# A change to a kernel

A Trainium2 kernel in raw Bass. Each change is traced through the code before it is run; then its result is given, and at the end why.

## The inputs

The reference program's inputs, by name, type and shape:

~~~text
x: float32 [4, 256, 128]
ctx_1024: float32 [4, 256, 128]
g_xattn: float32 [1]
g_ffn: float32 [1]
L0_xattn_wq: float32 [128, 128]
L0_xattn_bq: float32 [128]
L0_xattn_wk: float32 [128, 128]
L0_xattn_bk: float32 [128]
L0_xattn_wv: float32 [128, 128]
L0_xattn_bv: float32 [128]
L0_xattn_wo: float32 [128, 128]
L0_xattn_bo: float32 [128]
L0_xattn_pos_bias: float32 [256, 256]
L0_xattn_gamma: float32 [128]
L0_xattn_beta: float32 [128]
L0_xattn_w1: float32 [128, 512]
L0_xattn_b1: float32 [512]
L0_xattn_w2: float32 [512, 128]
L0_xattn_b2: float32 [128]
L0_ffn_w12: float32 [8, 512, 128]
L0_ffn_w3: float32 [8, 128, 256]
L0_ffn_gate_w: float32 [8, 128]
~~~

## The kernel

This version passes the check below. Parts that the changes do not touch are left out, as marked.

~~~python
from contextlib import ExitStack
import concourse.bass as bass
from concourse import mybir
from concourse.alu_op_type import AluOpType as ALU
F32 = mybir.dt.float32
F32R = mybir.dt.float32r
U32 = mybir.dt.uint32
ACT = mybir.ActivationFunctionType
AX = mybir.AxisListType
P = 128
B, T, D = 4, 256, 128
N = B * T
TILES = N // P
TPB = T // P
HID = 512
HCH = HID // P
E = 8
EH = 256
# ... lines 19 to 21 left out
HALVES = 2
HALF = N // HALVES
HT = TILES // HALVES
# ... lines 25 to 73 stand in the diff
    timed = [(at, name, i) for name, ats in STEP_AT.items() for i, at in enumerate(ats)]
    timed += [(at, name, None) for name, at in WEIGHTS_AT.items()]
    for name, ats in (("weights high", HI_AT), ("weights low", LO_AT), ("unit in", IN_AT), ("hidden", HID_AT),
                      ("hidden split", SPLIT_AT), ("unit out", OUT_AT), ("expert sum", SUM_AT)):
        timed += [(at, name, i) for i, at in enumerate(ats)]
    return [(name, i) for _, name, i in sorted(timed, key=lambda t: t[0])]
STEPS = steps()
MAIN = [0, 2, 4, 5]
AUX = [1, 3, 4, 5]
# ... lines 83 to 93 stand in the diff
def build(nc, x_in, ctx_in, ident_in, cols_in, rows_in, pos_in, wa_in, w1_in, w2_in, gate_in, experts_in, out):
    with ExitStack() as stack:
        def sb(name, shape, dt=F32):
            return stack.enter_context(nc.sbuf_tensor(name, shape, dt))
        def sem(name):
            return stack.enter_context(nc.semaphore(name))
        x = sb("x", [P, TILES, D])
        cx = sb("cx", [P, TILES, D])
        ident = sb("ident", [P, P])
        cols = sb("cols", [P, N_COLS])
        rows = sb("rows", [P, N_ROWS, D])
        pos = sb("pos", [P, TPB, T])
        gate = sb("gate", [P, E])
        raw = sb("raw", [P, RAW_SLOTS, EXPERT_COLS])
        wa, w1, w2 = sb("wa", [P, 4, D]), sb("w1", [P, HID]), sb("w2", [P, HCH, D])
        ewT = sb("ewT", [P, TPB, T])
        ex_hi, ex_lo = sb("ex_hi", [P, E, EXPERT_COLS], F32R), sb("ex_lo", [P, E, EXPERT_COLS], F32R)
        wmax, wneg = sb("wmax", [P, TPB]), sb("wneg", [P, TPB])
        st = sb("st", [P, 4, TILES, 6])
        mv = sb("mv", [P, 4, TILES, 2])
# ... lines 114 to 126 stand in the diff
        n1 = sb("n1", [P, B, TPB, D])
        aT = sb("aT", [P, B, T])
# ... lines 129 to 135 stand in the diff
        topi = sb("topi", [P, HT, 8], U32)
        topf = sb("topf", [P, HT, 2])
        gap, tgap = sb("gap", [P, HT]), sb("tgap", [P, HT])
        pw = sb("pw", [P, 2, HT])
        chosen = sb("chosen", [P, 2, HT, E])
        probs = sb("probs", [P, HT, E])
        pT = sb("pT", [E, HALF])
        pall = sb("pall", [P, E, HALF])
        p_dram = nc.dram_tensor("p_dram", (HALVES, E, HALF), F32, kind="Internal").ap()
# ... lines 145 to 147 left out
        acc = sb("acc", [P, N])
        bank = [stack.enter_context(nc.psum_tensor(f"bank{i}", [P, 512], F32)) for i in range(8)]
        ld_x = [sem(f"ld_x{b}") for b in range(B)]
        ld_cx = [sem(f"ld_cx{h}") for h in range(HALVES)]
        ld_ident, ld_cols, ld_rows = sem("ld_ident"), sem("ld_cols"), sem("ld_rows")
        ld_pos, ld_gate, ld_wa, ld_w1, ld_w2 = sem("ld_pos"), sem("ld_gate"), sem("ld_wa"), sem("ld_w1"), sem("ld_w2")
        ld_raw = [sem(f"ld_raw{s}") for s in range(RAW_SLOTS)]
        p_out, out_done = sem("p_out"), sem("out_done")
        p_back = [sem(f"p_back{e}") for e in range(E)]
# ... lines 157 to 170 stand in the diff
        xf_done, xfTlo_done = sem("xf_done"), sem("xfTlo_done")
        sc_done, top_done, topi_done, topf_done = sem("sc_done"), sem("top_done"), sem("topi_done"), sem("topf_done")
        gap_done, pw_done, is_done, chosen_done = sem("gap_done"), sem("pw_done"), sem("is_done"), sem("chosen_done")
        probs_done, pT_done = sem("probs_done"), sem("pT_done")
        last_lo_done = sem("last_lo_done")
# ... lines 176 to 188 stand in the diff
        h1_ready, h2_ready, y_ready = sem("h1_ready"), sem("h2_ready"), sem("y_ready")
        def parts(u):
            return (slice(0, T), slice(T, HALF)) if u == UNITS - 1 else (slice(0, HALF),)
        def y_bank(v, part):
            return bank[H1_BANK[(UNITS - ECH) % 2] if part else Y_BANK[v % 2]]
        def tok(b):
            return slice(TPB * b, TPB * b + TPB)
        def f32(ap):
            return ap.bitcast(F32)
        block = stack.enter_context(nc.Block())
        @block.sync
        def _(sp):
            sp.dma_start(x[:, tok(0), :], x_in[:, tok(0), :]).then_inc(ld_x[0], 16)
            sp.dma_start(x[:, tok(1), :], x_in[:, tok(1), :]).then_inc(ld_x[1], 16)
            sp.dma_start(cx[:, 0:HT, :], ctx_in[:, 0:HT, :]).then_inc(ld_cx[0], 16)
            sp.dma_start(wa[:, :, :], wa_in).then_inc(ld_wa, 16)
            for b in (2, 3):
                sp.dma_start(x[:, tok(b), :], x_in[:, tok(b), :]).then_inc(ld_x[b], 16)
            sp.dma_start(cx[:, HT:TILES, :], ctx_in[:, HT:TILES, :]).then_inc(ld_cx[1], 16)
            sp.dma_start(w1[:, :], w1_in).then_inc(ld_w1, 16)
            sp.dma_start(w2[:, :, :], w2_in).then_inc(ld_w2, 16)
            for e in range(E):
# ... lines 211 to 213 left out
            for h in range(HALVES):
# ... lines 215 to 217 left out
                for e in range(E):
# ... lines 219 to 221 left out
            sp.wait_ge(acc_done, E * HALVES)
            sp.dma_start(out[:, HALF:HALF + T], acc[:, HALF:HALF + T]).then_inc(out_done, 16)
            sp.wait_ge(acc_done, E * HALVES + 1)
            sp.dma_start(out[:, HALF + T:N], acc[:, HALF + T:N]).then_inc(out_done, 16)
            sp.wait_ge(out_done, 16 * 3)
        @block.gpsimd
        def _(pool):
            def inv_std(norm, b):
                pool.wait_ge(ve_done[norm], b + 1)
                pool.tensor_tensor(rstd[:, norm, tok(b)], ve[:, norm, tok(b)], mhalf[:, :],
                                   ALU.pow).then_inc(rstd_done[norm], 1)
            def split_low(e, part):
                cut = (slice(0, 2 * EH), slice(2 * EH, EXPERT_COLS))[part]
                pool.wait_ge(whi_done, e + 1)
                pool.tensor_tensor(ex_lo[:, e, cut], raw[:, e % RAW_SLOTS, cut], f32(ex_hi[:, e, cut]),
                                   ALU.subtract).then_inc(wlo_done, 1)
            def x_with_beta(b):
                pool.wait_ge(pre_done, 2)
                pool.wait_ge(xn_done, TPB * (b + 1))
# ... lines 241 to 261 stand in the diff
                if u >= HID_SLOTS:
                    pool.wait_ge(y_ready, u - HID_SLOTS + 1)
                pool.tensor_tensor(hid_lo[:, s, :], hid[:, s, :], f32(hid_hi[:, s, :]),
                                   ALU.subtract).then_inc(hidlo_done, 1)
            pool.memset(mhalf[:, :], -0.5).then_inc(half_set, 1)
            pool.wait_ge(half_set, 1)
# ... lines 268 to 279 stand in the diff
                    inv_std(2, i)
                if step == "x1":
                    inv_std(3, i)
                if step == "weights low":
# ... lines 284 to 286 left out
                if step == "band":
# ... lines 288 to 297 left out
                if step == "exp":
                    pool.wait_ge(ld_rows, 16)
                    pool.wait_ge(gates_done, 2)
                    pool.tensor_scalar(tgamma[:, :], rows[:, R_GAMMA, :], tx[:, 0:1], None,
# ... lines 302 to 309 stand in the diff
            def stats(norm, b, src):
                for i in range(TPB):
                    t = TPB * b + i
                    dve.bn_stats(st[:, norm, t, :], src[:, i, :]).then_inc(st_done[norm], 1)
                for i in range(TPB):
                    t = TPB * b + i
                    dve.wait_ge(st_done[norm], t + 1)
                    dve.bn_aggr(mv[:, norm, t, :], st[:, norm, t, :]).then_inc(mv_done[norm], 1)
                dve.wait_ge(mv_done[norm], TPB * (b + 1))
                dve.tensor_scalar(ve[:, norm, tok(b)], mv[:, norm, tok(b), 1], EPS, None,
                                  ALU.add).then_inc(ve_done[norm], 1)
# ... lines 321 to 324 left out
            def shift_of(norm, b):
                dve.wait_ge(rstd_done[norm], b + 1)
                dve.scalar_tensor_tensor(out=shift[:, norm, tok(b)], in0=mv[:, norm, tok(b), 0], scalar=-1.0,
                                         in1=rstd[:, norm, tok(b)], op0=ALU.mult,
                                         op1=ALU.mult).then_inc(shift_done[norm], 1)
            def ln_x_plus_ctx(b):
                dve.wait_ge(rstd_done[0], b + 1)
                for i in range(TPB):
                    t = TPB * b + i
                    dve.tensor_scalar(emb[:, t, :], x[:, t, :], mean(0, t), inv(0, t),
                                      ALU.subtract, ALU.mult).then_inc(xn_done, 1)
                if b % 2 == 0:
                    dve.wait_ge(ld_cx[b // 2], 16)
                dve.wait_ge(xn_done, TPB * (b + 1))
                dve.tensor_tensor(emb[:, tok(b), :], emb[:, tok(b), :], cx[:, tok(b), :],
# ... lines 340 to 352 stand in the diff
                                         scalar=cols[:, C_BV:C_BV + 1], in1=ekT[:, b, :],
                                         op0=ALU.add, op1=ALU.mult).then_inc(ekv_done, 1)
            def aft_out(b):
                dve.wait_ge(aft_ready, b + 1)
                dve.scalar_tensor_tensor(out=y[:, b, :], in0=eq[:, b, :], scalar=1.0, in1=bank[MAIN[b]][:, T:2 * T],
                                         op0=ALU.add, op1=ALU.mult).then_inc(den_done, 1)
                dve.wait_ge(den_done, b + 1)
                for i in range(TPB):
                    cut = slice(P * i, P * i + P)
                    dve.reciprocal(y[:, b, cut], y[:, b, cut]).then_inc(rden_done, 1)
                    dve.wait_ge(rden_done, TPB * b + i + 1)
                    dve.tensor_tensor(y[:, b, cut], y[:, b, cut], bank[MAIN[b]][:, cut], ALU.mult).then_inc(y_done, 1)
            def tiles_in(psum):
                return psum[:, 0:T].rearrange("p (i d) -> p i d", i=TPB)
            def centred_z2_times_gamma(b):
                dve.wait_ge(mv_done[2], TPB * (b + 1))
                if b == 0:
# ... lines 370 to 376 stand in the diff
                dve.wait_ge(rstd_done[2], b + 1)
                dve.wait_ge(xtb_done, b + 1)
                for i in range(TPB):
                    t = TPB * b + i
                    dve.wait_ge(n2g_done, t + 1)
                    dve.scalar_tensor_tensor(out=x[:, t, :], in0=ab[:, b, i, :], scalar=inv(2, t),
                                             in1=x[:, t, :], op0=ALU.mult, op1=ALU.add).then_inc(x1_done, 1)
                dve.wait_ge(x1_done, TPB * (b + 1))
# ... lines 385 to 392 stand in the diff
                dve.tensor_copy(sc[:, :, :], bank[SCORE_BANK[h]][:, 0:HT * E].rearrange("p (t e) -> p t e", e=E)) \
                   .then_inc(sc_done, 1)
                dve.wait_ge(sc_done, h + 1)
                for t in range(HT):
                    dve.max(top[:, t, :], sc[:, t, :]).then_inc(top_done, 1)
                for t in range(HT):
                    dve.wait_ge(top_done, HT * h + t + 1)
                    dve.max_index(topi[:, t, :], top[:, t, :], sc[:, t, :]).then_inc(topi_done, 1)
                dve.tensor_tensor(gap[:, :], top[:, :, 0], top[:, :, 1], ALU.subtract).then_inc(gap_done, 1)
# ... lines 402 to 404 left out
                for k in range(2):
                    dve.tensor_tensor(chosen[:, k, :, :],
                                      cols[:, C_IOTA:C_IOTA + E].unsqueeze(1).broadcast_to([P, HT, E]),
                                      topf[:, :, k:k + 1].broadcast_to([P, HT, E]),
                                      ALU.is_equal).then_inc(is_done, 1)
            def route(h):
                dve.wait_ge(tgap_done, h + 1)
                for k, slope in ((0, halftf), (1, neghalftf)):
                    dve.tensor_scalar(pw[:, k, :], tgap[:, :], slope[:, 0:1], halftf[:, 0:1],
                                      ALU.mult, ALU.add).then_inc(pw_done, 1)
                for k in range(2):
                    dve.wait_ge(is_done, 2 * h + k + 1)
                    dve.wait_ge(pw_done, 2 * h + k + 1)
                    dve.tensor_tensor(chosen[:, k, :, :], chosen[:, k, :, :],
                                      pw[:, k, :].unsqueeze(2).broadcast_to([P, HT, E]),
                                      ALU.mult).then_inc(chosen_done, 1)
                dve.wait_ge(chosen_done, 2 * (h + 1))
                dve.tensor_tensor(probs[:, :, :], chosen[:, 0, :, :], chosen[:, 1, :, :],
                                  ALU.add).then_inc(probs_done, 1)
            def copy_pT(h):
# ... lines 425 to 427 left out
                dve.tensor_copy(pT[:, :], bank[PT_BANK[h]][0:E, :]).then_inc(pT_done, 1)
            def hidden(u):
                dve.wait_ge(h2_ready, u + 1)
                for i, cut in enumerate(parts(u)):
                    dve.wait_ge(silu_done, u + i + 1)
                    dve.tensor_tensor(hid[:, u % HID_SLOTS, cut], hid[:, u % HID_SLOTS, cut],
                                      bank[H2_BANK[u % 2]][:, cut], ALU.mult).then_inc(hid_done, 1)
            def last_hidden_low():
                s = (UNITS - 1) % HID_SLOTS
                for i, cut in enumerate(parts(UNITS - 1)):
                    dve.wait_ge(hidhi_done, UNITS + i)
                    dve.tensor_tensor(hid_lo[:, s, cut], hid[:, s, cut], f32(hid_hi[:, s, cut]),
                                      ALU.subtract).then_inc(last_lo_done, 1)
            def add_expert(v):
                h, e = divmod(v, E)
                dve.wait_ge(p_back[e], 16 * (h + 1))
                for i, cut in enumerate(parts(ECH * v + ECH - 1)):
                    dve.wait_ge(y_ready, ECH * (v + 1) + i)
                    dve.tensor_tensor(pall[:, e, cut], pall[:, e, cut], y_bank(v, i)[:, cut],
                                      ALU.mult).then_inc(yp_done, 1)
                    if e == 0:
                        dve.wait_ge(x1T_done, 2 * (h + 1))
# ... lines 450 to 452 left out
                    tokens = slice(HALF * h + cut.start, HALF * h + cut.stop)
                    dve.tensor_tensor(acc[:, tokens], acc[:, tokens], pall[:, e, cut], ALU.add).then_inc(acc_done, 1)
            for step, i in STEPS:
                if step == "x stats":
                    dve.wait_ge(ld_x[i], 16)
                    stats(0, i, x[:, tok(i), :])
                if step == "emb":
                    ln_x_plus_ctx(i)
                if step == "key maximum":
                    key_max(i)
                if step == "ekv":
                    key_times_value(i)
                if step == "y":
# ... lines 466 to 485 stand in the diff
                    gated_x1(i)
                if step == "xf":
# ... lines 488 to 493 stand in the diff
                    route(i)
                if step == "probs transposed":
# ... lines 496 to 502 left out
                if step == "exp":
                    for r in range(TPB):
                        dve.wait_ge(band_done, TPB + r + 1)
                        dve.tensor_reduce(wmax[:, r:r + 1], pos[:, r, :], AX.X, ALU.max).then_inc(wmax_done, 1)
                    dve.wait_ge(wmax_done, TPB)
                    dve.tensor_scalar(wneg[:, :], wmax[:, :], -1.0, None, ALU.mult).then_inc(wneg_done, 1)
                    dve.wait_ge(ld_cols, 16)
                    dve.tensor_scalar(negbq[:, :], cols[:, C_BQ:C_BQ + 1], -1.0, None, ALU.mult).then_inc(consts_done, 1)
                    dve.wait_ge(gates_done, 2)
                    dve.tensor_scalar(halftf[:, :], tf[:, :], 0.5, None, ALU.mult).then_inc(consts_done, 1)
                    dve.tensor_scalar(neghalftf[:, :], tf[:, :], -0.5, None, ALU.mult).then_inc(consts_done, 1)
        @block.scalar
        def _(act):
            act.dma_start(ident[:, :], ident_in).then_inc(ld_ident, 16)
            act.dma_start(cols[:, :], cols_in).then_inc(ld_cols, 16)
            act.dma_start(pos[:, :, :], pos_in).then_inc(ld_pos, 16)
            act.dma_start(rows[:, :, :], rows_in).then_inc(ld_rows, 16)
            act.dma_start(gate[:, :], gate_in).then_inc(ld_gate, 16)
            def copy(dst, src):
                return act.activation(dst, src, ACT.Copy)
            def split_high(e):
                act.wait_ge(ld_raw[e % RAW_SLOTS], 16 * (e // RAW_SLOTS + 1))
                copy(ex_hi[:, e, :], raw[:, e % RAW_SLOTS, :]).then_inc(whi_done, 1)
            def normalize(norm, b, dst, src, done):
                act.wait_ge(shift_done[norm], b + 1)
                for i in range(TPB):
                    t = TPB * b + i
                    act.activation(dst(i), src(i), ACT.Identity, bias=shift[:, norm, t:t + 1],
                                   scale=rstd[:, norm, t:t + 1]).then_inc(done, 1)
# ... lines 532 to 537 stand in the diff
                               bias=kbias[:, b:b + 1]).then_inc(ek_done, 1)
            def exp_query(b):
                if b == 0:
                    act.wait_ge(consts_done, 1)
                act.wait_ge(q_ready, b + 1)
                act.activation(eq[:, b, :], bank[MAIN[b]][:, 0:T], ACT.Exp, bias=negbq[:, 0:1],
                               scale=-1.0).then_inc(eq_done, 1)
            def copy_kv(b):
                act.wait_ge(kvT_ready, b + 1)
                copy(kv[:, b, :, :, :].rearrange("p i k d -> p (i k d)"),
                     bank[AUX[b]][:, :]).then_inc(kv_done, 1)
            def a_transposed(b):
                act.wait_ge(n1T_ready, b + 1)
                act.activation(aT[:, b, :], bank[MAIN[b]][:, T:2 * T], ACT.Identity, bias=cols[:, C_BETA:C_BETA + 1],
                               scale=cols[:, C_GAMMA:C_GAMMA + 1]).then_inc(aT_done, 1)
            def relu(b, s):
                act.wait_ge(ff1_ready[b], s + 1)
                for c in range(2):
                    act.activation(hr[:, b, 2 * s + c, :], bank[[AUX, MAIN][s][b]][:, T * c:T * c + T], ACT.Relu,
# ... lines 557 to 565 stand in the diff
                    act.wait_ge(hidlo_done, u - HID_SLOTS + 1)
                for cut in parts(u):
                    act.activation(hid[:, u % HID_SLOTS, cut], bank[H1_BANK[u % 2]][:, cut],
                                   ACT.Silu).then_inc(silu_done, 1)
            def hidden_high(u):
                if u >= HID_SLOTS:
                    act.wait_ge(y_ready, u - HID_SLOTS + 1)
                for i, cut in enumerate(parts(u)):
                    act.wait_ge(hid_done, u + i + 1)
# ... lines 575 to 585 stand in the diff
                    exp_query(i)
                if step == "ek and ekv transposed":
                    copy_kv(i)
                if step == "a":
                    a_transposed(i)
                if step == "feed forward 0":
                    relu(i, 0)
                if step == "feed forward 1":
                    relu(i, 1)
                if step == "xf transposed":
                    xfT_high(i)
                if step == "top 2":
                    act.wait_ge(gap_done, i + 1)
                    act.activation(tgap[:, :], gap[:, :], ACT.Tanh, scale=0.5).then_inc(tgap_done, 1)
# ... lines 600 to 605 left out
                if step == "band":
                    act.wait_ge(ld_cols, 16)
                    act.activation(tx[:, :], cols[:, C_GX:C_GX + 1], ACT.Tanh).then_inc(gates_done, 1)
                    act.activation(tf[:, :], cols[:, C_GF:C_GF + 1], ACT.Tanh).then_inc(gates_done, 1)
                if step == "exp":
                    act.wait_ge(wneg_done, 1)
                    for r in range(TPB):
                        act.activation(pos[:, r, :], pos[:, r, :], ACT.Exp, bias=wneg[:, r:r + 1]).then_inc(ew_done, 1)
                if step == "ew":
                    act.wait_ge(ewT_ready, 1)
                    copy(ewT[:, :, :].rearrange("p i t -> p (i t)"), bank[EW_BANK][:, :]).then_inc(ewT_done, 1)
            act.wait_ge(acc_done, E)
            act.dma_start(out[:, 0:HALF], acc[:, 0:HALF]).then_inc(out_done, 16)
        @block.tensor
        def _(pe):
            def product(dst, w_hi, w_lo, m_hi, m_lo, first=True, last=True):
                pe.matmul(dst, w_hi, m_hi, start=first, stop=False)
                pe.matmul(dst, w_hi, m_lo, start=False, stop=False)
                return pe.matmul(dst, w_lo, m_hi, start=False, stop=last)
            def transpose_emb(b):
                pe.wait_ge(emb_done, b + 1)
                for i in range(TPB):
                    mm = pe.transpose(bank[MAIN[b]][:, P * i:P * i + P], emb[:, TPB * b + i, :], ident[:, :])
                mm.then_inc(embT_ready, 1)
            def project(dst, w, b):
                return pe.matmul(dst, wa[:, w, :], embT[:, b, :], start=True, stop=True)
            def keys_values(b):
                if b == 0:
                    pe.wait_ge(ld_wa, 16)
                pe.wait_ge(embT_done, b + 1)
                project(bank[AUX[b]][:, 0:T], WK, b)
                project(bank[AUX[b]][:, T:2 * T], WV, b).then_inc(kv_ready, 1)
            def queries(b):
                if AUX[b] == MAIN[b]:
                    pe.wait_ge(ekv_done, b + 1)
                project(bank[MAIN[b]][:, 0:T], WQ, b).then_inc(q_ready, 1)
            def kvT(b):
                pe.wait_ge(ekv_done, b + 1)
                if AUX[b] == MAIN[b]:
                    pe.wait_ge(eq_done, b + 1)
                for i in range(TPB):
                    for k, src in enumerate((ekvT, ekT)):
                        mm = pe.transpose(bank[AUX[b]][:, P * (2 * i + k):P * (2 * i + k + 1)],
                                          src[:, b, P * i:P * i + P], ident[:, :])
                mm.then_inc(kvT_ready, 1)
            def aft(b):
# ... lines 652 to 655 left out
                for k in (1, 0):
                    for i in range(TPB):
                        mm = pe.matmul(bank[MAIN[b]][:, T * k:T * k + T], kv[:, b, i, k, :], ewT[:, i, :],
# ... lines 659 to 668 stand in the diff
                for i in range(TPB):
                    mm = pe.transpose(bank[MAIN[b]][:, T + P * i:T + P * i + P], n1[:, b, i, :], ident[:, :])
                mm.then_inc(n1T_ready, 1)
            def ff1(b, s):
                if s == 0:
                    if b == 0:
                        pe.wait_ge(ld_w1, 16)
                    pe.wait_ge(aT_done, b + 1)
                elif AUX[b] == MAIN[b]:
                    pe.wait_ge(hr_done[b], HCH // 2)
                for c in range(2):
                    cut = slice(P * (2 * s + c), P * (2 * s + c) + P)
                    mm = pe.matmul(bank[[AUX, MAIN][s][b]][:, T * c:T * c + T], w1[:, cut], aT[:, b, :],
                                   start=True, stop=True)
                mm.then_inc(ff1_ready[b], 1)
            def ff2(b):
# ... lines 685 to 694 stand in the diff
                for i in range(TPB):
                    pe.transpose(bank[AUX[b]][:, T + P * i:T + P * i + P], x[:, TPB * b + i, :], ident[:, :])
                for i in range(TPB):
                    mm = pe.transpose(bank[MAIN[b]][:, P * i:P * i + P], xf[:, b, i, :], ident[:, :])
# ... lines 699 to 712 stand in the diff
                for t in range(HT):
                    mm = pe.transpose(bank[PT_BANK[h]][0:E, P * t:P * t + P], probs[:, t, :], ident[:, :])
                mm.then_inc(pT_ready, 1)
            def expert_in(u):
                h, e, c = u // UPH, u % UPH // ECH, u % ECH
                pe.wait_ge(wlo_done, 2 * e + 1)
                pe.wait_ge(xfTlo_done, 2 * (h + 1))
                pe.wait_ge(x1T_done, 2 * (h + 1))
                tokens = slice(HALF * h, HALF * h + HALF)
                for part, (banks, freed, ready) in enumerate(((H1_BANK, silu_done, h1_ready),
# ... lines 723 to 725 left out
                    cut = slice(EH * part + P * c, EH * part + P * c + P)
                    product(bank[banks[u % 2]][:, :], ex_hi[:, e, cut], ex_lo[:, e, cut],
                            xfT_hi[:, tokens], xfT_lo[:, tokens]).then_inc(ready, 1)
            def expert_out(u):
# ... lines 730 to 735 left out
                cut = slice(2 * EH + D * c, 2 * EH + D * c + D)
                if u < UNITS - 1:
                    pe.wait_ge(hidlo_done, u + 1)
                for i, tokens in enumerate(parts(u + ECH - 1 - c)):
                    if u == UNITS - 1:
                        pe.wait_ge(last_lo_done, i + 1)
                    mm = product(y_bank(v, i)[:, tokens], ex_hi[:, e, cut], ex_lo[:, e, cut],
                                 hid_hi[:, u % HID_SLOTS, tokens], hid_lo[:, u % HID_SLOTS, tokens],
                                 first=(c == 0), last=(c == ECH - 1))
                    if u == UNITS - 1 or i + 1 == len(parts(u + ECH - 1 - c)):
                        mm.then_inc(y_ready, 1)
# ... lines 747 to 750 left out
            for step, i in STEPS:
# ... lines 752 to 771 left out
                if step == "xf transposed":
                    xf_x1_T(i)
                if step == "scores":
                    scores(i)
                if step == "probs transposed":
# ... lines 777 to 781 left out
                if step == "exp":
                    pe.wait_ge(ew_done, TPB)
                    for k in range(TPB):
                        for r in range(TPB):
                            mm = pe.transpose(bank[EW_BANK][:, T * k + P * r:T * k + P * r + P],
                                              pos[:, r, P * k:P * k + P], ident[:, :])
                    mm.then_inc(ewT_ready, 1)
def kernel(**inputs):
    import numpy as np
# ... lines 791 to 793 left out
    g = {k: np.asarray(v) for k, v in inputs.items()}
    a = {k[len("L0_xattn_"):]: v for k, v in g.items() if k.startswith("L0_xattn_")}
    f = {k[len("L0_ffn_"):]: v for k, v in g.items() if k.startswith("L0_ffn_")}
    def token_rows(v):
        return v.reshape(TILES, P, D).transpose(1, 0, 2)
# ... lines 799 to 807 stand in the diff
        "x_in": token_rows(g["x"]),
        "ctx_in": token_rows(g["ctx_1024"]),
        "ident_in": np.eye(P, dtype=np.float32),
        "cols_in": cols,
        "rows_in": rows,
        "pos_in": a["pos_bias"].reshape(TPB, P, T).transpose(1, 0, 2),
        "wa_in": np.stack([a[n] for n in ("wq", "wk", "wv", "wo")], axis=1),
        "w1_in": a["w1"],
        "w2_in": a["w2"].reshape(HCH, P, D).transpose(1, 0, 2),
# ... lines 817 to 820 left out
    feeds = {k: np.ascontiguousarray(v) for k, v in feeds.items()}
    aps = [nc.dram_tensor(k, v.shape, mb.dt.from_np(v.dtype), kind="ExternalInput").ap() for k, v in feeds.items()]
    out = nc.dram_tensor("out", (P, N), mb.dt.float32, kind="ExternalOutput").ap()
    build(nc, *aps, out)
    done = run_bass_kernel_spmd(nc, [feeds], core_ids=[0])
    return done.results[0]["out"].T.reshape(B, T, D)
~~~

## The check

Each version is built for the chip and then run in the instruction-level simulator with its race detector on. The run must end, and the outputs must be finite and agree with the reference within bounds. A version can fail by a data race, a semaphore race, a deadlock, NaN or inf, wrong values, a read of memory that it has not written, or a refusal by the build. The simulator fills memory that was never written with NaN and refuses most reads of bytes that still belong to an earlier tile. The race detector takes semaphore waits and drains, with what follows from them, as order. Queue order serves between TensorE's matmuls and transposes, except in the row-tile case below; on another engine it does not order a compute instruction's write after an earlier compute instruction's read, whatever the distance. It also counts as data races, when nothing orders them, two engines on one PSUM bank and 32-partition quadrant, reads included; two matmuls from different row tiles of one tiling mode into one bank and quadrant; and two Pool instructions in which different Q7 cores both read or both write the same 16 partitions, the cores being counted from each operand's start partition. A wait on an engine's compute instruction covers its earlier compute instructions. Most reads of SBUF or PSUM bytes last written under another tensor's name are refused, padding included.

## Change 1, to the kernel above

~~~diff
--- before.py
+++ after.py
@@ -25,49 +25,49 @@
 UPH = E * ECH
 UNITS = HALVES * UPH
 STEP_AT = {
-    "x stats": (0, 1, 11, 17),
-    "emb": (2, 5, 19, 27),
-    "emb transposed": (4, 6, 24, 35),
-    "keys and values": (7, 8, 30, 40),
-    "key maximum": (10, 16, 31, 50),
-    "query": (12, 21, 46, 58),
-    "emb + bo": (37, 42, 45, 72),
-    "x + beta": (38, 44, 57, 85),
-    "ekv": (13, 25, 33, 55),
-    "ek and ekv transposed": (15, 29, 48, 62),
-    "aft": (22, 32, 52, 66),
-    "y": (28, 49, 68, 70),
-    "attention": (39, 51, 75, 81),
-    "z1 stats": (54, 60, 76, 82),
-    "n1": (59, 69, 78, 89),
-    "a": (65, 77, 86, 92),
-    "a + b2": (61, 73, 90, 112),
-    "feed forward 0": (71, 83, 95, 99),
-    "feed forward 1": (74, 84, 100, 108),
-    "feed forward 2": (79, 91, 105, 115),
-    "z2 stats": (87, 94, 109, 122),
-    "z2 times gamma": (88, 97, 116, 132),
-    "x1": (93, 102, 120, 139),
-    "xf": (96, 104, 138, 151),
-    "xf transposed": (101, 107, 152, 166),
-    "xf low": (106, 114, 163, 168),
-    "scores": (111, 174),
-    "top 2": (118, 188),
-    "route": (134, 193),
-    "probs transposed": (140, 215),
+    "x stats": (0, 2, 9, 12),
+    "emb transposed": (1, 3, 17, 20),
+    "emb": (5, 6, 14, 21),
+    "keys and values": (7, 8, 24, 25),
+    "emb + bo": (10, 13, 27, 56),
+    "query": (15, 16, 47, 48),
+    "key maximum": (26, 28, 36, 38),
+    "ek and ekv transposed": (30, 41, 50, 51),
+    "x + beta": (32, 85, 90, 134),
+    "ekv": (35, 37, 42, 43),
+    "aft": (46, 49, 53, 64),
+    "attention": (52, 58, 72, 76),
+    "y": (59, 60, 68, 77),
+    "z1 stats": (61, 62, 78, 81),
+    "n1": (63, 65, 79, 82),
+    "a": (66, 67, 83, 88),
+    "feed forward 0": (69, 70, 92, 94),
+    "feed forward 1": (71, 75, 96, 97),
+    "a + b2": (73, 74, 84, 104),
+    "feed forward 2": (80, 86, 107, 113),
+    "z2 stats": (89, 93, 103, 109),
+    "z2 times gamma": (91, 95, 108, 119),
+    "x1": (98, 100, 118, 138),
+    "xf": (101, 102, 151, 154),
+    "xf low": (105, 106, 171, 179),
+    "xf transposed": (110, 111, 173, 181),
+    "scores": (122, 199),
+    "top 2": (128, 196),
+    "route": (129, 208),
+    "probs transposed": (133, 226),
 }
-WEIGHTS_AT = {"band": 3, "exp": 9, "ew": 14}
-HI_AT = [18, 23, 26, 41, 64, 67, 113, 124]
-LO_AT = [20, 34, 36, 43, 47, 53, 56, 63, 80, 98, 103, 110, 117, 129, 133, 172]
-IN_AT = ([119, 121, 127, 128, 141, 144, 148, 155, 157, 167, 177, 179, 181, 183, 192, 198]
-         + [205, 207, 209, 213, 222, 227, 230, 231, 235, 238, 242, 246, 251, 264, 268, 270])
-HID_AT = ([123, 125, 135, 136, 142, 145, 150, 158, 162, 176, 178, 182, 187, 189, 200, 201]
-          + [208, 211, 218, 219, 225, 229, 233, 237, 240, 244, 248, 254, 262, 265, 273, 274])
-SPLIT_AT = ([126, 130, 137, 143, 147, 149, 160, 165, 169, 180, 185, 186, 195, 196, 203, 206]
-            + [214, 217, 224, 226, 234, 236, 245, 247, 253, 257, 259, 260, 269, 272, 276, 278])
-OUT_AT = ([131, 146, 154, 156, 159, 164, 171, 173, 184, 190, 191, 197, 199, 202, 210, 216]
-          + [221, 223, 228, 232, 241, 249, 250, 252, 256, 261, 266, 267, 275, 277, 279, 281])
-SUM_AT = [153, 161, 170, 175, 194, 204, 212, 220, 239, 243, 255, 258, 263, 271, 280, 282]
+WEIGHTS_AT = {"band": 4, "exp": 11, "ew": 29, "gate low": 112}
+HI_AT = [31, 44, 45, 54, 55, 57, 144, 163]
+LO_AT = [18, 19, 22, 23, 33, 34, 39, 40, 87, 99, 139, 152, 153, 158, 172, 197]
+IN_AT = [114, 115, 116, 123, 126, 145, 147, 148, 156, 157, 175, 184, 186, 191, 194, 195, 198, 204, 205, 209,
+         222, 231, 232, 233, 243, 244, 245, 251, 253, 255, 265, 276]
+HID_AT = [117, 121, 124, 131, 132, 140, 141, 143, 160, 165, 166, 174, 177, 178, 183, 193, 202, 203, 213, 219,
+          223, 227, 228, 234, 235, 240, 249, 259, 261, 262, 269, 275]
+SPLIT_AT = [120, 127, 135, 136, 137, 142, 149, 150, 162, 168, 169, 188, 190, 192, 210, 212, 214, 216, 221, 224,
+            225, 238, 239, 252, 256, 257, 258, 266, 267, 273, 274, 277]
+OUT_AT = [125, 130, 146, 155, 161, 167, 180, 182, 185, 187, 200, 201, 206, 211, 217, 218, 229, 230, 241, 242,
+          246, 247, 248, 254, 263, 264, 270, 271, 280, 281, 282, 283]
+SUM_AT = [159, 164, 170, 176, 189, 207, 215, 220, 236, 237, 250, 260, 268, 272, 278, 279]
 HID_SLOTS = 4
 WARM_UPS = 5
 def steps():
@@ -83,11 +83,11 @@
 H1_BANK, H2_BANK, Y_BANK = [0, 1], [2, 3], [6, 7]
 EW_BANK = 7
 SCORE_BANK, PT_BANK = [7, 4], [7, 5]
-C_BQ, C_BK, C_BV, C_GAMMA, C_BETA, C_B1 = 0, 1, 2, 3, 4, 5
+C_BQ, C_BK, C_BV, C_GAMMA, C_BETA, C_BO, C_B2, C_B1 = 0, 1, 2, 3, 4, 5, 6, 7
 C_GX = C_B1 + HCH
 C_GF, C_IOTA = C_GX + 1, C_GX + 2
 N_COLS = C_IOTA + E
-R_GAMMA, R_BETA, R_BO, R_B2, N_ROWS = 0, 1, 2, 3, 4
+R_GAMMA, R_BETA, N_ROWS = 0, 1, 2
 WQ, WK, WV, WO = 0, 1, 2, 3
 RAW_SLOTS = 4
 EXPERT_COLS = 2 * EH + ECH * D
@@ -114,13 +114,13 @@
         ve = sb("ve", [P, 4, TILES])
         rstd, shift = sb("rstd", [P, 4, TILES]), sb("shift", [P, 4, TILES])
         mhalf = sb("mhalf", [P, TPB])
-        kmax, kneg, kbias = sb("kmax", [P, B]), sb("kneg", [P, B]), sb("kbias", [P, B])
+        kneg, kbias = sb("kneg", [P, B]), sb("kbias", [P, B])
         negbq = sb("negbq", [P, 1])
         tx, tf = sb("tx", [P, 1]), sb("tf", [P, 1])
         halftf, neghalftf = sb("halftf", [P, 1]), sb("neghalftf", [P, 1])
         tgamma, tbeta = sb("tgamma", [P, D]), sb("tbeta", [P, D])
         emb = sb("emb", [P, TILES, D])
-        embT = sb("embT", [P, B, T])
+        embT, residT = sb("embT", [P, B, T]), sb("residT", [P, B, T])
         ekT, ekvT, eq = sb("ekT", [P, B, T]), sb("ekvT", [P, B, T]), sb("eq", [P, B, T])
         kv = sb("kv", [P, B, TPB, 2, D])
         y = sb("y", [P, B, T])
@@ -129,7 +129,7 @@
         ab = sb("ab", [P, B, TPB, D])
         hr = sb("hr", [P, B, HCH, T])
         xf = sb("xf", [P, B, TPB, D])
-        xfT = sb("xfT", [P, N])
+        gate_hi, gate_lo = sb("gate_hi", [P, E], F32R), sb("gate_lo", [P, E], F32R)
         xfT_hi, xfT_lo = sb("xfT_hi", [P, N], F32R), sb("xfT_lo", [P, N], F32R)
         sc = sb("sc", [P, HT, E])
         top = sb("top", [P, HT, 8])
@@ -157,14 +157,14 @@
         half_set, band_done, pre_done, wlo_done = sem("half_set"), sem("band_done"), sem("pre_done"), sem("wlo_done")
         rstd_done = [sem(f"rstd{k}_done") for k in range(4)]
         shift_done = [sem(f"shift{k}_done") for k in range(4)]
-        hidlo_done, xtb_done, embb_done = sem("hidlo_done"), sem("xtb_done"), sem("embb_done")
+        hidlo_done, xtb_done = sem("hidlo_done"), sem("xtb_done")
         consts_done, zeros_done = sem("consts_done"), sem("zeros_done")
         wmax_done, wneg_done = sem("wmax_done"), sem("wneg_done")
         st_done = [sem(f"st{k}_done") for k in range(4)]
         mv_done = [sem(f"mv{k}_done") for k in range(4)]
         ve_done = [sem(f"ve{k}_done") for k in range(4)]
         xn_done, emb_done = sem("xn_done"), sem("emb_done")
-        kmax_done, kneg_done, kbias_done, ekv_done = sem("kmax_done"), sem("kneg_done"), sem("kbias_done"), sem("ekv_done")
+        kneg_done, kbias_done, ekv_done = sem("kneg_done"), sem("kbias_done"), sem("ekv_done")
         den_done, rden_done, y_done = sem("den_done"), sem("rden_done"), sem("y_done")
         n1_done = sem("n1_done")
         n2g_done, x1_done = sem("n2g_done"), sem("x1_done")
@@ -176,13 +176,13 @@
         hid_done, yp_done, acc_done = sem("hid_done"), sem("yp_done"), sem("acc_done")
         gates_done, ew_done, ewT_done, whi_done = sem("gates_done"), sem("ew_done"), sem("ewT_done"), sem("whi_done")
         embT_done, ek_done, eq_done, kv_done = sem("embT_done"), sem("ek_done"), sem("eq_done"), sem("kv_done")
-        aT_done = sem("aT_done")
+        aT_done, embTbo_done, aTb2_done = sem("aT_done"), sem("embTbo_done"), sem("aTb2_done")
         hr_done, ff1_ready = [sem(f"hr{b}_done") for b in range(B)], [sem(f"ff1_{b}_ready") for b in range(B)]
-        xfT_done, xfThi_done, x1T_done, tgap_done = sem("xfT_done"), sem("xfThi_done"), sem("x1T_done"), sem("tgap_done")
+        xfThi_done, x1T_done, tgap_done = sem("xfThi_done"), sem("x1T_done"), sem("tgap_done")
+        gatehi_done, gatelo_done = sem("gatehi_done"), sem("gatelo_done")
         silu_done, hidhi_done = sem("silu_done"), sem("hidhi_done")
         ewT_ready, embT_ready, kv_ready, q_ready = sem("ewT_ready"), sem("embT_ready"), sem("kv_ready"), sem("q_ready")
         kvT_ready, aft_ready, attn_ready = sem("kvT_ready"), sem("aft_ready"), sem("attn_ready")
-        z1_done, z2_done, ag_done, ab_done = sem("z1_done"), sem("z2_done"), sem("ag_done"), sem("ab_done")
         n1T_ready, ff2_ready = sem("n1T_ready"), sem("ff2_ready")
         xfT_ready = sem("xfT_ready")
         sc_ready, pT_ready = sem("sc_ready"), sem("pT_ready")
@@ -241,21 +241,6 @@
                 pool.tensor_tensor(x[:, tok(b), :], x[:, tok(b), :],
                                    tbeta[:, :].unsqueeze(1).broadcast_to([P, TPB, D]),
                                    ALU.add).then_inc(xtb_done, 1)
-            def emb_plus_bo(b):
-                pool.wait_ge(embT_ready, b + 1)
-                pool.tensor_tensor(emb[:, tok(b), :], emb[:, tok(b), :],
-                                   rows[:, R_BO, :].unsqueeze(1).broadcast_to([P, TPB, D]),
-                                   ALU.add).then_inc(embb_done, 1)
-            def a_plus_b2(b):
-                pool.wait_ge(n1_done, TPB * (b + 1))
-                pool.tensor_tensor(ab[:, b, :, :], n1[:, b, :, :],
-                                   rows[:, R_GAMMA, :].unsqueeze(1).broadcast_to([P, TPB, D]),
-                                   ALU.mult).then_inc(ag_done, 1)
-                pool.wait_ge(ag_done, b + 1)
-                pool.wait_ge(pre_done, 3)
-                pool.tensor_tensor(ab[:, b, :, :], ab[:, b, :, :],
-                                   rows[:, R_B2, :].unsqueeze(1).broadcast_to([P, TPB, D]),
-                                   ALU.add).then_inc(ab_done, 1)
             def hidden_low(u):
                 pool.wait_ge(hidhi_done, u + 1)
                 s = u % HID_SLOTS
@@ -268,12 +253,8 @@
             for step, i in STEPS:
                 if step == "x stats":
                     inv_std(0, i)
-                if step == "emb + bo":
-                    emb_plus_bo(i)
                 if step == "x + beta":
                     x_with_beta(i)
-                if step == "a + b2":
-                    a_plus_b2(i)
                 if step == "z1 stats":
                     inv_std(1, i)
                 if step == "z2 stats":
@@ -302,8 +283,6 @@
                                        ALU.mult).then_inc(pre_done, 1)
                     pool.tensor_scalar(tbeta[:, :], rows[:, R_BETA, :], tx[:, 0:1], None,
                                        ALU.mult).then_inc(pre_done, 1)
-                    pool.tensor_tensor(rows[:, R_B2, :], rows[:, R_B2, :], rows[:, R_BETA, :],
-                                       ALU.add).then_inc(pre_done, 1)
         @block.vector
         def _(dve):
             dve.memset(zeros[:, :], 0.0).then_inc(zeros_done, 1)
@@ -340,13 +319,12 @@
                                   ALU.add).then_inc(emb_done, 1)
             def key_max(b):
                 dve.wait_ge(kv_ready, b + 1)
-                dve.tensor_reduce(kmax[:, b:b + 1], bank[AUX[b]][:, 0:T], AX.X, ALU.max).then_inc(kmax_done, 1)
-                dve.wait_ge(kmax_done, b + 1)
-                dve.tensor_scalar(kneg[:, b:b + 1], kmax[:, b:b + 1], cols[:, C_BK:C_BK + 1], -1.0,
-                                  ALU.add, ALU.mult).then_inc(kneg_done, 1)
+                dve.tensor_reduce(kneg[:, b:b + 1], bank[AUX[b]][:, 0:T], AX.X, ALU.max,
+                                  negate=True).then_inc(kneg_done, 1)
                 dve.wait_ge(kneg_done, b + 1)
-                dve.tensor_scalar(kbias[:, b:b + 1], kneg[:, b:b + 1], cols[:, C_BK:C_BK + 1], None,
-                                  ALU.add).then_inc(kbias_done, 1)
+                dve.scalar_tensor_tensor(out=kbias[:, b:b + 1], in0=kneg[:, b:b + 1], scalar=cols[:, C_BK:C_BK + 1],
+                                         in1=cols[:, C_BK:C_BK + 1], op0=ALU.subtract,
+                                         op1=ALU.add).then_inc(kbias_done, 1)
             def key_times_value(b):
                 dve.wait_ge(ek_done, b + 1)
                 dve.scalar_tensor_tensor(out=ekvT[:, b, :], in0=bank[AUX[b]][:, T:2 * T],
@@ -370,7 +348,7 @@
                     dve.wait_ge(pre_done, 2)
                 for i in range(TPB):
                     t = TPB * b + i
-                    dve.scalar_tensor_tensor(out=ab[:, b, i, :], in0=ab[:, b, i, :],
+                    dve.scalar_tensor_tensor(out=ab[:, b, i, :], in0=tiles_in(bank[AUX[b]])[:, i, :],
                                              scalar=mean(2, t),
                                              in1=tgamma[:, :], op0=ALU.subtract, op1=ALU.mult).then_inc(n2g_done, 1)
             def gated_x1(b):
@@ -385,8 +363,7 @@
                 stats(3, b, x[:, tok(b), :])
             def xfT_low(b):
                 dve.wait_ge(xfThi_done, b + 1)
-                dve.wait_ge(xfT_done, b + 1)
-                dve.tensor_tensor(xfT_lo[:, T * b:T * b + T], xfT[:, T * b:T * b + T],
+                dve.tensor_tensor(xfT_lo[:, T * b:T * b + T], bank[MAIN[b]][:, 0:T],
                                   f32(xfT_hi[:, T * b:T * b + T]), ALU.subtract).then_inc(xfTlo_done, 1)
             def pick_top2(h):
                 dve.wait_ge(sc_ready, h + 1)
@@ -466,20 +443,12 @@
                     aft_out(i)
                 if step == "z1 stats":
                     dve.wait_ge(attn_ready, i + 1)
-                    dve.wait_ge(embb_done, i + 1)
-                    dve.tensor_tensor(n1[:, i, :, :], tiles_in(bank[AUX[i]]), emb[:, tok(i), :],
-                                      ALU.add).then_inc(z1_done, 1)
-                    dve.wait_ge(z1_done, i + 1)
-                    stats(1, i, n1[:, i, :, :])
+                    stats(1, i, tiles_in(bank[AUX[i]]))
                 if step == "n1":
                     shift_of(1, i)
                 if step == "z2 stats":
                     dve.wait_ge(ff2_ready, i + 1)
-                    dve.wait_ge(ab_done, i + 1)
-                    dve.tensor_tensor(ab[:, i, :, :], tiles_in(bank[AUX[i]]), ab[:, i, :, :],
-                                      ALU.add).then_inc(z2_done, 1)
-                    dve.wait_ge(z2_done, i + 1)
-                    stats(2, i, ab[:, i, :, :])
+                    stats(2, i, tiles_in(bank[AUX[i]]))
                 if step == "z2 times gamma":
                     centred_z2_times_gamma(i)
                 if step == "x1":
@@ -488,6 +457,9 @@
                     shift_of(3, i)
                 if step == "xf low":
                     xfT_low(i)
+                if step == "gate low":
+                    dve.wait_ge(gatehi_done, 1)
+                    dve.tensor_tensor(gate_lo[:, :], gate[:, :], f32(gate_hi[:, :]), ALU.subtract).then_inc(gatelo_done, 1)
                 if step == "top 2":
                     pick_top2(i)
                 if step == "route":
@@ -532,6 +504,16 @@
             def copy_embT(b):
                 act.wait_ge(embT_ready, b + 1)
                 copy(embT[:, b, :], bank[MAIN[b]][:, 0:T]).then_inc(embT_done, 1)
+            def embT_plus_bo(b):
+                if b == 0:
+                    act.wait_ge(ld_cols, 16)
+                act.wait_ge(embT_done, b + 1)
+                act.activation(residT[:, b, :], embT[:, b, :], ACT.Identity,
+                               bias=cols[:, C_BO:C_BO + 1]).then_inc(embTbo_done, 1)
+            def aT_plus_b2(b):
+                act.wait_ge(aT_done, b + 1)
+                act.activation(residT[:, b, :], aT[:, b, :], ACT.Identity,
+                               bias=cols[:, C_B2:C_B2 + 1]).then_inc(aTb2_done, 1)
             def exp_key(b):
                 act.wait_ge(kbias_done, b + 1)
                 act.activation(ekT[:, b, :], bank[AUX[b]][:, 0:T], ACT.Exp,
@@ -557,9 +539,8 @@
                                    bias=cols[:, C_B1 + 2 * s + c:C_B1 + 2 * s + c + 1]).then_inc(hr_done[b], 1)
             def xfT_high(b):
                 act.wait_ge(xfT_ready, b + 1)
+                copy(acc[:, T * b:T * b + T], bank[AUX[b]][:, T:2 * T]).then_inc(x1T_done, 1)
                 copy(xfT_hi[:, T * b:T * b + T], bank[MAIN[b]][:, 0:T]).then_inc(xfThi_done, 1)
-                copy(xfT[:, T * b:T * b + T], bank[MAIN[b]][:, 0:T]).then_inc(xfT_done, 1)
-                copy(acc[:, T * b:T * b + T], bank[AUX[b]][:, T:2 * T]).then_inc(x1T_done, 1)
             def silu(u):
                 act.wait_ge(h1_ready, u + 1)
                 if u >= HID_SLOTS:
@@ -575,11 +556,18 @@
                     copy(hid_hi[:, u % HID_SLOTS, cut], hid[:, u % HID_SLOTS, cut]).then_inc(hidhi_done, 1)
             for step, i in STEPS:
                 if step == "n1":
-                    normalize(1, i, lambda k: n1[:, i, k, :], lambda k: n1[:, i, k, :], n1_done)
+                    normalize(1, i, lambda k: n1[:, i, k, :], lambda k: bank[AUX[i]][:, P * k:P * k + P], n1_done)
                 if step == "xf":
                     normalize(3, i, lambda k: xf[:, i, k, :], lambda k: x[:, TPB * i + k, :], xf_done)
                 if step == "keys and values":
                     copy_embT(i)
+                if step == "emb + bo":
+                    embT_plus_bo(i)
+                if step == "a + b2":
+                    aT_plus_b2(i)
+                if step == "gate low":
+                    act.wait_ge(ld_gate, 16)
+                    copy(gate_hi[:, :], gate[:, :]).then_inc(gatehi_done, 1)
                 if step == "key maximum":
                     exp_key(i)
                 if step == "query":
@@ -659,10 +647,14 @@
                                        start=(i == 0), stop=(i == TPB - 1))
                 mm.then_inc(aft_ready, 1)
             def attention(b):
-                for i in range(TPB):
-                    pe.wait_ge(y_done, TPB * b + (TPB if AUX[b] == MAIN[b] else i + 1))
-                    mm = pe.matmul(bank[AUX[b]][:, P * i:P * i + P], y[:, b, P * i:P * i + P], wa[:, WO, :],
-                                   start=True, stop=True)
+                pe.wait_ge(embTbo_done, b + 1)
+                if AUX[b] == MAIN[b]:
+                    pe.wait_ge(y_done, TPB * (b + 1))
+                for i in range(TPB):
+                    cut = slice(P * i, P * i + P)
+                    pe.matmul(bank[AUX[b]][:, cut], residT[:, b, cut], ident[:, :], start=True, stop=False)
+                    pe.wait_ge(y_done, TPB * b + i + 1)
+                    mm = pe.matmul(bank[AUX[b]][:, cut], y[:, b, cut], wa[:, WO, :], start=False, stop=True)
                 mm.then_inc(attn_ready, 1)
             def n1T(b):
                 pe.wait_ge(n1_done, TPB * (b + 1))
@@ -685,10 +677,13 @@
                 if b == 0:
                     pe.wait_ge(ld_w2, 16)
                 pe.wait_ge(hr_done[b], HCH)
-                for i in range(TPB):
+                pe.wait_ge(aTb2_done, b + 1)
+                for i in range(TPB):
+                    cut = slice(P * i, P * i + P)
+                    pe.matmul(bank[AUX[b]][:, cut], residT[:, b, cut], ident[:, :], start=True, stop=False)
                     for c in range(HCH):
-                        mm = pe.matmul(bank[AUX[b]][:, P * i:P * i + P], hr[:, b, c, P * i:P * i + P], w2[:, c, :],
-                                       start=(c == 0), stop=(c == HCH - 1))
+                        mm = pe.matmul(bank[AUX[b]][:, cut], hr[:, b, c, cut], w2[:, c, :],
+                                       start=False, stop=(c == HCH - 1))
                 mm.then_inc(ff2_ready, 1)
             def xf_x1_T(b):
                 pe.wait_ge(xf_done, TPB * (b + 1))
@@ -699,14 +694,14 @@
                 mm.then_inc(xfT_ready, 1)
             def scores(h):
                 if h == 0:
-                    pe.wait_ge(ld_gate, 16)
-                pe.wait_ge(xfT_done, 2 * (h + 1))
+                    pe.wait_ge(gatelo_done, 1)
+                pe.wait_ge(xfTlo_done, 2 * (h + 1))
                 if SCORE_BANK[h] in MAIN:
                     pe.wait_ge(x1T_done, 2 * (h + 1))
                 for t in range(HT):
                     cut = slice(HALF * h + P * t, HALF * h + P * t + P)
-                    mm = pe.matmul(bank[SCORE_BANK[h]][:, E * t:E * t + E], xfT[:, cut], gate[:, :],
-                                   start=True, stop=True)
+                    mm = product(bank[SCORE_BANK[h]][:, E * t:E * t + E], xfT_hi[:, cut], xfT_lo[:, cut],
+                                 gate_hi[:, :], gate_lo[:, :])
                 mm.then_inc(sc_ready, 1)
             def probsT(h):
                 pe.wait_ge(probs_done, h + 1)
@@ -799,9 +794,9 @@
     def on_partitions(v):
         return v.reshape(-1, P).T
     iota = np.tile(np.arange(E, dtype=np.float32), (P, 1))
-    cols = np.concatenate([on_partitions(a[n]) for n in ("bq", "bk", "bv", "gamma", "beta", "b1")]
+    cols = np.concatenate([on_partitions(a[n]) for n in ("bq", "bk", "bv", "gamma", "beta", "bo", "b2", "b1")]
                           + [np.tile(g[n].reshape(1, 1), (P, 1)) for n in ("g_xattn", "g_ffn")] + [iota], axis=1)
-    rows = np.stack([np.tile(a[n], (P, 1)) for n in ("gamma", "beta", "bo", "b2")], axis=1)
+    rows = np.stack([np.tile(a[n], (P, 1)) for n in ("gamma", "beta")], axis=1)
     experts = np.concatenate([f["w12"].transpose(2, 0, 1),
                               f["w3"].reshape(E, D, ECH, P).transpose(3, 0, 2, 1).reshape(P, E, ECH * D)], axis=2)
     feeds = {
~~~

### Trace

1. Hunks in order.
 - The step tables are rewritten, with a new "gate low" at 112.
 - `cols` gains `C_BO` and `C_B2`; `rows` shrinks to two.
 - `kmax` and `xfT` go; `residT`, `gate_hi` and `gate_lo` come. Semaphores follow.
 - Pool loses `emb_plus_bo`, `a_plus_b2` and the third `pre_done`.
 - `key_max` becomes two DVE instructions.
 - z1 and z2 stay in `bank[AUX[b]]`, read by DVE and ACT.
 - `xfT_low` reads `bank[MAIN[b]]`.
 - ACT gains `embT_plus_bo`, `aT_plus_b2` and the gate copy; `xfT_high` is reordered.
 - PE adds `residT` through `ident`; `scores` uses `product`. Host feeds follow.

2. Do removed waits remain anywhere? `pre_done, 3` was only in `a_plus_b2`. The waits on `embb_done`, `ab_done`, `z1_done`, `z2_done` and `xfT_done` go with their increments. `pre_done` now tops out at 2, and both printed waits ask for 2.

3. Space: `residT` adds 4 KiB per partition, `xfT` frees 4 KiB, and `rows` frees 1 KiB. Growth is negative.

4. Who writes `residT`, and can the second write pass a reader? `embT_plus_bo(b)` waits `embT_done, b + 1`; its ACT steps 10, 13, 27, 56 follow the copies at 7, 8, 24, 25. `aT_plus_b2(b)` waits `aT_done`. Before that ACT waited `n1T_ready, b + 1`, from PE transposes later than attention(b), whose matmuls are therefore finished. The overwrite is ordered.

5. Does the PSUM seed survive? For i=0, `start=True` writes columns 0:128, then `start=False` adds. For i=1, `start=True` clears the bank's bits, but group 0 is already closed. The Trainium skill's PSUM page says the clear touches bits, not data. ff2 has the same shape with four additions. Values: `residT.T @ ident` gives emb+bo by token, then gamma·n1+beta+b2, as before.

6. Attention writes bank 1 or 3 before y is ready for b=0,1. Earlier reads there are `key_max`, `exp_key` and ekv, covered by `ekv_done` before kvT, and `copy_kv`. The `kv_done` wait in aft stands in left-out lines; its matmuls read `kv`, but that line is not printed. For b=2,3 the bank equals MAIN, and `y_done, TPB * (b + 1)` comes first.

7. z1 in PSUM: DVE stats read after `attn_ready`. ACT normalize waits `shift_done[1]`, which follows the stats through `ve_done` and `rstd_done`, so the two engines do not meet in the bank. n1T waits all of `n1_done`, so bank 4 or 5 is quiet. ff1(b,0) rewrites AUX only after `aT_done`.

8. z2 in PSUM: stats and the gamma instruction are both DVE reads. `xf_x1_T` writes AUX after `xf_done`, downstream of `x1_done`, which waited `n2g_done`. No overlap. PSUM inputs: one each, fp32, which DVE may read.

9. `xfT_low` for b=2 reads bank 4. Could ACT's acc copy still be reading it? The acc copy now precedes `xfT_hi`, and DVE waits `xfThi_done, b + 1`, covering it. Rewriters: expert_in waits `xfTlo_done` and `x1T_done` at 2 for banks 0 to 3; scores(1) on bank 4 waits `xfTlo_done, 4`, and probsT follows it.

10. `key_max`: -max is formed, then (kneg - bk) + bk, equal to the old value apart from rounding order. This takes `negate=True` as negating the result, which the Trainium skill does not say. `kneg_done` separates the two instructions; `ld_cols` was waited at step 11.

11. Gate split: `copy(gate_hi)` waits `ld_gate`, DVE waits `gatehi_done`, and PE waits `gatelo_done`. All operands of `product` are F32R as in expert_in; the output is 8 columns. The dropped low-by-low term is tiny. Scores should still rank alike.

12. Does the early order deadlock? PE step 1 waits emb at DVE 5, which needs only x stats and the first context load. PE 20 waits DVE 21. PE 30 waits ekv(0) at DVE 35, which needs ACT 26. Pool 18 waits `whi_done` from ACT 31; Pool 22 from ACT 44; Pool 39 from ACT 54. ACT up to 54 needs Pool only through step 12. ACT 55 splits expert 4, whose slot 0 needs low splits at Pool 18 and 19; the loader's wait is left out.

13. Middle: PE 52 waits y(0) at DVE 59, which needs aft_ready 1 from PE 46. PE 76 waits DVE 77, which needs PE 64. DVE 105 waits xfT_high(0) at ACT and PE 110; before that PE runs ff2(2) at 107, needing ACT 84 and 96. DVE 109 waits ff2(3) at PE 113, which needs ACT 97 and 104. x1(3) at 138 needs Pool 134. None returns to the waiter.

14. Unit pipeline. The call sites of `silu` are left out. Hidden split 5 (ACT 142) precedes unit in 5 (145), so silu has to sit on the "hidden" steps; the traced order assumes that. First units: IN(2) at PE 116 waits unit 0's silu and product at 117, whose inputs came at PE 114.

15. Middle units: hidden(10) at 166 waits PE 175; PE needs OUT(5) at 167 and the transpose at 173, both supplied. ACT 169 waits `y_ready, 7`, from OUT(6) at PE 180, whose `hidlo_done, 7` came at Pool 149 and whose bank was freed by sum 1 at 164. Then DVE 171 is released by ACT 173. DVE 176 waits OUT(7) at 182. DVE 196 waits scores(1) at PE 199, which needs DVE 179. ACT 225 waits OUT(16) at 229, after probsT(1), fed by DVE 208.

16. Last units: HID(31) at 275 waits IN(31) at PE 276, needing hidden(29) at 262. Sum 14 at 278 waits `y_ready, 30`, from PE 281. Sum 15 follows OUT(31). Expert 7's low parts at Pool 172 and 197 precede PE 194 and 217; they need ACT 163. The order drains.

17. Weighing: no printed line breaks order, legality or values. The riskiest new access is DVE's read of `bank[MAIN[b]]` in `xfT_low` for b=2,3, closed by `dve.wait_ge(xfThi_done, b + 1)` with the acc copy issued ahead. Remaining doubt is the left-out silu placement and score precision. The forecast is a pass.

Verdict before the run: it passes the check (chance of passing: 85 in 100).

### Result

The version passed the check. It also gave the right result on a Trainium2 chip.

## Why change 1 passed

A near version deadlocked:

~~~text
DeadlockException: Deadlock detected!
simulate(): machine quiescent with 32 timeline(s) still parked — deadlock:
  core 0 I-1312: parked on SemWait { wait: SyncWait { sync_type: semaphore, id: 192, ant_name: Some("kv_done"), wait_mode: sem_ge_imm, wait_value: Some(4), wait_reg: None }, receive_overhead_ns: 12 }
  core 0 I-161: parked on SemWait { wait: SyncWait { sync_type: semaphore, id: 155, ant_name: Some("ve1_done"), wait_mode: sem_ge_imm, wait_value: Some(3), wait_reg: None }, receive_overhead_ns: 35 }
[cut]
~~~

From that version to this one (the hunks that bear on the fault; one other is left out):

~~~diff
--- before.py
+++ after.py
@@ -26,47 +26,47 @@
 UNITS = HALVES * UPH
 STEP_AT = {
-    "x stats": (0, 1, 11, 17),
-    "emb": (2, 5, 19, 27),
-    "emb transposed": (4, 6, 24, 35),
-    "keys and values": (7, 8, 30, 40),
-    "key maximum": (10, 16, 31, 50),
-    "query": (12, 21, 46, 58),
-    "emb + bo": (37, 42, 45, 72),
-    "x + beta": (38, 44, 57, 85),
-    "ekv": (13, 25, 33, 55),
-    "ek and ekv transposed": (15, 29, 48, 62),
-    "aft": (22, 32, 52, 66),
-    "y": (28, 49, 68, 70),
-    "attention": (39, 51, 75, 81),
-    "z1 stats": (54, 60, 76, 82),
-    "n1": (59, 69, 78, 89),
-    "a": (65, 77, 86, 92),
-    "a + b2": (61, 73, 90, 112),
-    "feed forward 0": (71, 83, 95, 99),
-    "feed forward 1": (74, 84, 100, 108),
-    "feed forward 2": (79, 91, 105, 115),
-    "z2 stats": (87, 94, 109, 122),
-    "z2 times gamma": (88, 97, 116, 132),
-    "x1": (93, 102, 120, 139),
-    "xf": (96, 104, 138, 151),
-    "xf transposed": (101, 107, 152, 166),
-    "xf low": (106, 114, 163, 168),
-    "scores": (111, 174),
-    "top 2": (118, 188),
-    "route": (134, 193),
-    "probs transposed": (140, 215),
+    "x stats": (0, 2, 9, 12),
+    "emb transposed": (1, 3, 17, 20),
+    "emb": (5, 6, 14, 21),
+    "keys and values": (7, 8, 24, 25),
+    "emb + bo": (10, 13, 27, 56),
+    "query": (15, 16, 47, 48),
+    "key maximum": (26, 28, 36, 38),
+    "ek and ekv transposed": (30, 41, 50, 51),
+    "x + beta": (32, 85, 90, 134),
+    "ekv": (35, 37, 42, 43),
+    "aft": (46, 49, 53, 64),
+    "attention": (52, 58, 72, 76),
+    "y": (59, 60, 68, 77),
+    "z1 stats": (61, 62, 78, 81),
+    "n1": (63, 65, 79, 82),
+    "a": (66, 67, 83, 88),
+    "feed forward 0": (69, 70, 92, 94),
+    "feed forward 1": (71, 75, 96, 97),
+    "a + b2": (73, 74, 84, 104),
+    "feed forward 2": (80, 86, 107, 113),
+    "z2 stats": (89, 93, 103, 109),
+    "z2 times gamma": (91, 95, 108, 119),
+    "x1": (98, 100, 118, 138),
+    "xf": (101, 102, 151, 154),
+    "xf low": (105, 106, 171, 179),
+    "xf transposed": (110, 111, 173, 181),
+    "scores": (122, 199),
+    "top 2": (128, 196),
+    "route": (129, 208),
+    "probs transposed": (133, 226),
 }
-WEIGHTS_AT = {"band": 3, "exp": 9, "ew": 14, "gate low": 22.5}
-HI_AT = [18, 23, 26, 41, 64, 67, 113, 124]
-LO_AT = [20, 34, 36, 43, 47, 53, 56, 63, 80, 98, 103, 110, 117, 129, 133, 172]
-IN_AT = ([119, 121, 127, 128, 141, 144, 148, 155, 157, 167, 177, 179, 181, 183, 192, 198]
-         + [205, 207, 209, 213, 222, 227, 230, 231, 235, 238, 242, 246, 251, 264, 268, 270])
-HID_AT = ([123, 125, 135, 136, 142, 145, 150, 158, 162, 176, 178, 182, 187, 189, 200, 201]
-          + [208, 211, 218, 219, 225, 229, 233, 237, 240, 244, 248, 254, 262, 265, 273, 274])
-SPLIT_AT = ([126, 130, 137, 143, 147, 149, 160, 165, 169, 180, 185, 186, 195, 196, 203, 206]
-            + [214, 217, 224, 226, 234, 236, 245, 247, 253, 257, 259, 260, 269, 272, 276, 278])
-OUT_AT = ([131, 146, 154, 156, 159, 164, 171, 173, 184, 190, 191, 197, 199, 202, 210, 216]
-          + [221, 223, 228, 232, 241, 249, 250, 252, 256, 261, 266, 267, 275, 277, 279, 281])
-SUM_AT = [153, 161, 170, 175, 194, 204, 212, 220, 239, 243, 255, 258, 263, 271, 280, 282]
+WEIGHTS_AT = {"band": 4, "exp": 11, "ew": 29, "gate low": 112}
+HI_AT = [31, 44, 45, 54, 55, 57, 144, 163]
+LO_AT = [18, 19, 22, 23, 33, 34, 39, 40, 87, 99, 139, 152, 153, 158, 172, 197]
+IN_AT = [114, 115, 116, 123, 126, 145, 147, 148, 156, 157, 175, 184, 186, 191, 194, 195, 198, 204, 205, 209,
+         222, 231, 232, 233, 243, 244, 245, 251, 253, 255, 265, 276]
+HID_AT = [117, 121, 124, 131, 132, 140, 141, 143, 160, 165, 166, 174, 177, 178, 183, 193, 202, 203, 213, 219,
+          223, 227, 228, 234, 235, 240, 249, 259, 261, 262, 269, 275]
+SPLIT_AT = [120, 127, 135, 136, 137, 142, 149, 150, 162, 168, 169, 188, 190, 192, 210, 212, 214, 216, 221, 224,
+            225, 238, 239, 252, 256, 257, 258, 266, 267, 273, 274, 277]
+OUT_AT = [125, 130, 146, 155, 161, 167, 180, 182, 185, 187, 200, 201, 206, 211, 217, 218, 229, 230, 241, 242,
+          246, 247, 248, 254, 263, 264, 270, 271, 280, 281, 282, 283]
+SUM_AT = [159, 164, 170, 176, 189, 207, 215, 220, 236, 237, 250, 260, 268, 272, 278, 279]
 HID_SLOTS = 4
 WARM_UPS = 5
~~~

The easiest place to break is ACT's own queue. `aT_plus_b2(b)` begins with `act.wait_ge(aT_done, b + 1)`, and `aT_done` is incremented only by `a_transposed(b)`, on the same engine. ACT therefore has to reach "a" before "a + b2" for every b. The new tables do that: `"a": (66, 67, 83, 88)` against `"a + b2": (73, 74, 84, 104)`.

The near version had the new ACT code with the old tables: "a" at 65 and "a + b2" at 61 for b=0. ACT parks at 61 on an increment that it would issue at 65. `copy_kv(3)`, at 62, stays behind it, so `kv_done` never reaches 4. The message names that wait; likely it is `aft(3)` at 66, whose wait is left out. DVE then likely stops in y(3) at 70, before z1 stats(2) at 76, and Pool parks on `ve1_done` 3. ACT's own parked line is in the cut part.

In the old kernel that order was harmless, because Pool ran `a_plus_b2` and waited on `n1_done`. The rule comes from the code: an in-order queue cannot pass a wait whose increment stands later in that queue. The other differences, the place of "gate low" and the one hunk left out, are not needed to explain this message.

The trace in hindsight. Steps 12 to 16, the walk through the new tables, carried the forecast. The pair that decides, 66, 67, 83, 88 before 73, 74, 84, 104, was never compared. Step 4 only says "`aT_plus_b2(b)` waits `aT_done`", and step 13 takes ACT 84 as supplied.

Step 10 is false in "apart from rounding order": -kmax - bk, then + bk, rounds as the old -(kmax + bk), then + bk.

Steps 6, 12 and 14 rested on left-out lines: the `kv_done` wait, the loader's wait and the place of `silu`. Step 14 marked its placement as assumed. The pass and the chip run settle the open doubts about the silu placement and the score precision for the tested inputs.

To carry over. When work moves to an engine that also produces the semaphore it waits on, compare for every index the step of the increment with the step of the wait in that engine's own order.
